# A change to a kernel

A Trainium2 kernel in Tile for eight cores. Each change is traced through the code before it is run; then its result is given, and at the end why.

## The inputs

From the reference program:

~~~python
kernel_name = 'mk_adj_preln_d4_adj_r2_753952'
~~~

The reference program's inputs, by name, type and shape, before any split over the cores:

~~~text
x: bfloat16 [1354, 256]
adj: bfloat16 [1354, 1354]
L0_gnn_Wq: bfloat16 [256, 256]
L0_gnn_bq: bfloat16 [256]
L0_gnn_Wk: bfloat16 [256, 256]
L0_gnn_bk: bfloat16 [256]
L0_gnn_Wv: bfloat16 [256, 256]
L0_gnn_bv: bfloat16 [256]
L1_gnn_W_sa: bfloat16 [256, 256]
L1_gnn_a_sa: bfloat16 [1, 512]
L1_gnn_W_gcnb: bfloat16 [256, 256]
L1_gnn_b_gcnb: bfloat16 [256]
L1_gnn_Wa: bfloat16 [1, 512]
L1_gnn_ba: bfloat16 [1]
L1_gnn_Wb: bfloat16 [1, 512]
L1_gnn_bb: bfloat16 [1]
L2_gnn_W: bfloat16 [256, 256]
L2_gnn_b: bfloat16 [256]
L3_gnn_W: bfloat16 [256, 256]
L3_gnn_U: bfloat16 [256, 256]
~~~

## The kernel

This version passes the check below. Parts that the changes do not touch are left out, as marked.

~~~python
import numpy as np
import ml_dtypes
import concourse.bass as bass
from concourse import mybir
BF = mybir.dt.bfloat16
F32 = mybir.dt.float32
AF = mybir.ActivationFunctionType
OP = mybir.AluOpType
AX = mybir.AxisListType
N, D, NC = 1354, 256, 8
Q = 170
NT = (96, 74)
WT = (96, 80)
NCH = (6, 5)
C0 = (0, 6)
C = 11
BIG = 1.0e30
VW = 258
BANKS = ((0, 3), (3, 3), (6, 3), (9, 2))
TBANKS = (((0, 5), (5, 5), (10, 1)), ((0, 6), (6, 5)))
ALL = [list(range(NC))]
def input_shard_spec():
    return {}
# ... lines 24 to 37 left out
def kernel(tc, ins, outs):
    with tc.manual_schedule():
        _body(tc, ins, outs)
def _body(tc, ins, outs):
# ... lines 42 to 50 left out
    def within(v, lo, hi):
        return nc.s_assert_within(v, lo, hi, skip_runtime_bounds_check_because=why)
# ... lines 53 to 55 left out
    with tc.sbuf_pool(name="sb", bufs=1) as sb, tc.psum_pool(name="ps", bufs=1) as ps:
        def S(shape, dt, name):
            return sb.tile(shape, dt, name=name)
        def bank(name, dt=F32):
            return ps.tile([128, 512 if dt == F32 else 1024], dt, name=name, tag="st", bufs=5)
        def small(name, dt=F32):
            return ps.tile([128, 512 if dt == F32 else 1024], dt, name=name, tag="sm", bufs=3)
        xt = S([96, 2, D], BF, "xt")
# ... lines 64 to 66 left out
        W = {}
        def wtile(nm):
            W[nm] = S([128, 2, D], BF, nm + "_s")
        def loadw(nm, eng):
            if nm not in W:
                wtile(nm)
            eng.dma_start(out=W[nm][:], in_=ins[nm][:, :].rearrange("(k p) f -> p k f", p=128))
        def loadr(nm, n, eng):
            W[nm] = S([1, n], BF, nm + "_s")
            src = ins[nm]
            src = src[:].unsqueeze(0) if len(src.shape) == 1 else src[:, :]
            eng.dma_start(out=W[nm][:], in_=src)
# ... lines 79 to 85 left out
        act.activation(warm_act[:, 0:1], warm_src[0:1, 0:1], AF.Exp)
        def warm(n, cols=512):
            w = small("warm")
            for _ in range(n):
                pe.matmul(w[:, 0:cols], warm_src[:, 0:128], warm_src[:, 0:cols], start=True, stop=True)
        loadw("L0_gnn_Wv", act)
        ident = S([128, 128], BF, "ident")
        onesb = S([128, 176], BF, "onesb")
# ... lines 94 to 100 left out
        ident2 = S([128, 128], BF, "ident2")
# ... lines 102 to 112 left out
        wcol = S([128, 3, 4], BF, "wcol")
# ... lines 114 to 119 left out
        ht = {i: S([128, 2, 176], BF, f"ht{i}") for i in (0, 1, 3)}
        gh = [[S([128, NCH[t], VW if i in (0, 3) else D], BF, f"gh{i}{t}") for t in range(2)] for i in range(4)]
        vn = {i: S([96, 2, D], BF, f"vn{i}") for i in (0, 3)}
        gt0 = [S([128, 2, NC, WT[t]], BF, f"gta{t}") for t in range(2)]
        gt3 = [S([128, 2, NC, WT[t]], BF, f"gtd{t}") for t in range(2)]
        go = [S([NT[t], NC, D], BF, f"go{t}") for t in range(2)]
        vn1 = S([96, 2, VW], BF, "vn1")
        gv1 = [S([128, NCH[t], VW], BF, f"gv1{t}") for t in range(2)]
# ... lines 128 to 141 left out
        with tc.collective(replica_groups=ALL, sems=16, shared_outs=shared) as cc:
            sem = list(cc.sems)
            nsem = [0]
            def send(dst, src, pattern, acquire, **sizes):
                s = sem[nsem[0]]
                nsem[0] += 1
                kw = {"sizes": sizes} if sizes else {}
                inc = cc.remote_dma_broadcast_einops(dst, src, remote_sem=s, repeat=pattern, **kw)
                return (s, inc, acquire)
            def send_all(calls):
                s = sem[nsem[0]]
                total, acquires = 0, []
                for f in calls:
                    i0 = nsem[0]
                    _, inc, acq = f()
                    nsem[0] = i0
                    total += inc
                    acquires += acq
                nsem[0] += 1
                return [(s, total, acquires)]
            def arrive(*tokens):
                for s, inc, acquire in tokens:
                    cc.wait_inc(s, inc, acquire=acquire)
            def send_rows(g, h, t):
                w = WT[t]
                return send(g[t][:, :, 0:D], h[0:w, t, :], "R (a c) f -> S (R a) c f", [g[t][:, :, 0:D]], a=16, c=NCH[t])
            def send_t(g, h, t):
                return send(g[t][:], h[:, :, t * 96:t * 96 + WT[t]], "R p k f -> S p k R f", [g[t][:]])
            def key_t(g, k, c):
                t = 0 if c < 6 else 1
                return g[t][:, k].rearrange("p r f -> p (r f)")[:, c - C0[t]::NCH[t]]
            def key_n(g, c):
                t = 0 if c < 6 else 1
                return g[t][:, c - C0[t]]
            def layernorm(i, src, pre, post, mid=None):
                st, mv, ve, rs, xc = [], [], [], [], []
                for t in range(2):
                    st.append(S([96, 6], F32, f"st{i}{t}"))
                    mv.append(S([96, 2], F32, f"mv{i}{t}"))
                    ve.append(S([96, 1], F32, f"ve{i}{t}"))
                    rs.append(S([96, 1], F32, f"rs{i}{t}"))
                    xc.append(S([96, D], F32, f"xc{i}{t}"))
                def stats(t):
                    dve.bn_stats(st[t][0:NT[t]], src[0:NT[t], t, :])
                def rstd(t):
                    n = NT[t]
                    dve.bn_aggr(mv[t][0:n], st[t][0:n])
                    dve.tensor_scalar(ve[t][0:n], mv[t][0:n, 1:2], 1e-5, None, OP.add)
                    pool.tensor_tensor(rs[t][0:n], ve[t][0:n], mhalf[0:n, 0:1], OP.pow)
                def center(t):
                    n = NT[t]
                    dve.tensor_scalar(xc[t][0:n], src[0:n, t, :], mv[t][0:n, 0:1], 0.0, OP.subtract, OP.max)
                pre(0)
                stats(0)
                rstd(0)
                center(0)
                pre(1)
                stats(1)
                act.mul(hn[i][0:96, 0, :], xc[0][:], rs[0][:])
                send0 = post(0)
                rstd(1)
                if send0:
                    send0()
                center(1)
                if mid:
                    mid(xc)
                dve.tensor_scalar(hn[i][0:74, 1, :], xc[1][0:74], rs[1][0:74], None, OP.mult)
                send1 = post(1)
                if send1:
                    send1()
                return xc, rs
            def transpose_own(i, t, eng):
                n = NT[t]
                pt = small(f"pt{i}{t}", BF)
                v = pt[:, 0:192].rearrange("p (k f) -> p k f", k=2)
                for k in range(2):
                    pe.transpose(v[:, k, 0:n], hn[i][0:n, t, k * 128:k * 128 + 128], ident[0:n, 0:n])
                dst = ht[i][:, :, t * 96:t * 96 + n]
                if eng is act:
                    act.copy(dst, v[:, :, 0:n])
                else:
                    dve.tensor_copy(dst, v[:, :, 0:n])
            def col_of(row_ap, n, p, off):
                for j in range(n):
                    pe.matmul(p[:, off + j:off + j + 1], row_ap[:, j * 128:(j + 1) * 128], onesb[0:1, 0:1],
                              start=True, stop=True, skip_group_check=True)
            def transpose_w(w, dst, tag):
                p = small(tag, BF)
                v = p[:, 0:512].rearrange("p (k f) -> p k f", k=2)
                for dk in range(2):
                    for ek in range(2):
                        pe.transpose(v[:, dk, ek * 128:ek * 128 + 128], w[:, ek, dk * 128:dk * 128 + 128], ident[:])
                act.copy(dst[:], v)
            def matw(lw, rw, dst, scale, tag):
                p = bank(tag)
                v = p[:].rearrange("p (k f) -> p k f", k=2)
                for dk in range(2):
                    for ek in range(2):
                        pe.matmul(v[:, dk, :], lw[:, ek, dk * 128:dk * 128 + 128], rw[:, ek, :],
                                  start=(dk == 0 and ek == 0), stop=(dk == 1 and ek == 1), skip_group_check=True)
                act.mul(dst[:], v, scale)
            def queries(m, hT, t, tag, eng, bias=None):
                n = NT[t]
                p = small(f"{tag}p{t}")
                v = p[:, 0:2 * n].rearrange("p (k f) -> p k f", k=2)
                g = S([128, 2, n], BF, f"{tag}{t}")
                for mk in range(2):
                    for k in range(2):
                        pe.matmul(v[:, mk, :], m[:, k, mk * 128:mk * 128 + 128], hT[:, k, t * 96:t * 96 + n],
                                  start=(mk == 0 and k == 0), stop=(k == 1), skip_group_check=True)
                if bias is None:
                    (act.copy if eng is act else dve.tensor_copy)(g[:], v)
                else:
                    for mk in range(2):
                        if eng is act:
                            act.activation(g[:, mk, :], v[:, mk, :], AF.Identity, bias=bias[:, mk:mk + 1])
                        else:
                            dve.tensor_scalar(g[:, mk, :], v[:, mk, :], bias[:, mk:mk + 1], None, OP.add)
                return g
            def values(i, w, t, eng):
                n = NT[t]
                p = small(f"vp{i}{t}")
                for k in range(2):
                    pe.matmul(p[0:n, 0:D], ht[i][:, k, t * 96:t * 96 + n], w[:, k, :], start=(k == 0), stop=(k == 1))
                (act.copy if eng is act else dve.tensor_copy)(vn[i][0:n, t, :], p[0:n, 0:D])
            Wq, Wk = W["L0_gnn_Wq"], W["L0_gnn_Wk"]
            m0 = S([128, 2, D], BF, "m0")
            matw(Wq, Wk, m0, 1.0 / 16.0, "m0p")
            wvT = S([128, 2, D], BF, "wvT")
            c0 = S([128, 2], F32, "c0")
            e_t0, e_h1, e_h2, e_t3 = [], [], [], []
            adjt = S([128, C, Q], BF, "adjt")
            def adj_blocks(t):
                n = NT[t]
                v = adjn[0:n, t, :].rearrange("p (r f) -> p r f", r=NC)
                dve.tensor_copy(adjb[0][0:n, t], v[:, :, 0:96])
                dve.tensor_copy(adjb[1][0:n, t, :, 0:74], v[:, :, 96:Q])
            adjp = [bank(f"adjp{b}", BF) for b in range(4)]
            def adj_tr(b, t):
                c_, nch = BANKS[b]
                n = NT[t]
                for j in range(nch):
                    kt = 0 if c_ + j < 6 else 1
                    src = adjb[kt][0:n, t].rearrange("p r f -> p (r f)")[:, c_ + j - C0[kt]::NCH[kt]]
                    pe.transpose(adjp[b][:, j * Q + t * 96:j * Q + t * 96 + n], src, ident[0:n, 0:n])
            def adj_evac(b, eng):
                c_, nch = BANKS[b]
                d = adjt[:, c_:c_ + nch, :]
                s = adjp[b][:, 0:nch * Q].rearrange("p (c f) -> p c f", f=Q)
                (act.copy if eng is act else dve.tensor_copy)(d, s)
            c0p = small("c0p")
            def post0(t):
                transpose_own(0, t, act)
                if t == 0:
                    warm(1)
                else:
                    adj_tr(2, 0)
                    adj_tr(3, 0)
                return lambda: e_t0.append(send_t(gt0, ht[0], t))
            def mid0(xc):
                adj_blocks(0)
                adj_tr(0, 0)
                adj_tr(1, 0)
                warm(1, 256)
# ... lines 306 to 312 left out
            adj_blocks(1)
            act.mul(c0[:], c0p[:, 0:2], 1.0 / 16.0)
            adj_tr(0, 1)
            adj_tr(1, 1)
            adj_evac(0, dve)
            adj_evac(1, act)
            g0 = [queries(m0, ht[0], 0, "g0", dve, c0)]
            adj_tr(2, 1)
            adj_tr(3, 1)
            adj_evac(2, dve)
            g0.append(queries(m0, ht[0], 1, "g0", act, c0))
            adj_evac(3, act)
            late = ("L1_gnn_W_gcnb", "L2_gnn_W", "L3_gnn_W", "L3_gnn_U")
            for nm in late:
                wtile(nm)
                pool.memset(W[nm][:, 0, 0:1], 0.0)
            adjc = S([128, 11, 176], BF, "adjc")
            pool.memset(adjc[:, :, 0:6], 0.0)
            pool.memset(adjc[:, :, 170:176], 1.0)
            pool.memset(adjc[:, 10, :], 0.0)
            diagt = S([128, C, Q], BF, "diagt")
            pool.memset(diagt[:, 0, 0:1], 0.0)
            pool.memset(wcol[:, :, 0:1], 0.0)
            for j, nm in enumerate(("L1_gnn_a_sa", "L1_gnn_Wa", "L1_gnn_Wb")):
# ... lines 337 to 355 left out
            pool.memset(srn[:], 0.0)
            def view(tile, t, nch):
                return tile[:, 0:nch * NT[t]].rearrange("p (c f) -> p c f", f=NT[t])
            def open_bank(tag, t, b, lhs, rhs, pads=False):
                c_, nch = TBANKS[t][b]
                n = NT[t]
                st = bank(f"{tag}{t}{b}")
                v = view(st, t, nch)
                pads = pads and c_ + nch > 6
                if pads:
                    pe.matmul(v, ident[:], padc[:, c_:c_ + nch].unsqueeze(2).to_broadcast([128, nch, n]),
                              start=True, stop=False, skip_group_check=True)
                pe.matmul(v, lhs[:], rhs[:, c_:c_ + nch, t * 96:t * 96 + n], start=not pads, stop=False, skip_group_check=True)
                return v
            def softmax(i, s, g, gt_e, between=None, idle=()):
                pm = [S([128, 3, NT[t]], BF, f"pm{i}{t}") for t in range(2)]
                nm = [S([NT[t], 1], BF, f"nm{i}{t}") for t in range(2)]
                et = [S([128, C, NT[t]], BF, f"et{i}{t}") for t in range(2)]
                def dots(t, b, j0=0):
                    c_, nch = TBANKS[t][b]
                    for j in range(j0, nch):
                        for k in range(2):
                            pe.matmul(s[t][b][:, j, :], key_t(gt, k, c_ + j), g[t][:, k, :],
                                      start=False, stop=(j == nch - 1 and k == 1), skip_group_check=True)
                def top(t, b):
                    dve.tensor_reduce(pm[t][:, b, :], s[t][b].rearrange("p c f -> p f c"), AX.X, OP.max)
                def flip(t):
                    p = small(f"mt{i}{t}", BF)
                    for b in range(2):
                        pe.transpose(p[0:NT[t], b * 128:b * 128 + 128], pm[t][:, b, :], ident[:])
                    return p
                def neg(t, p):
                    dve.tensor_reduce(nm[t][:], p[0:NT[t], 0:256], AX.X, OP.max, negate=True)
                def sub(t):
                    n = NT[t]
                    for b, (c_, nch) in enumerate(TBANKS[t]):
                        pe.matmul(s[t][b], nm[t][:].to_broadcast([n, 128]),
                                  ident[0:n, 0:n].unsqueeze(1).to_broadcast([n, nch, n]),
                                  start=False, stop=True, skip_group_check=True)
                    for b, (c_, nch) in enumerate(TBANKS[t]):
                        act.activation(et[t][:, c_:c_ + nch, :], s[t][b], AF.Exp)
                gt, e_t = gt_e
                idle = list(idle) + [None] * 4
                run = lambda f: f() if f else None
                arrive(e_t[0])
                dots(0, 0)
                top(0, 0)
                if between:
                    between[2]()
                    between[0]()
                else:
                    dots(1, 0)
                    top(1, 0)
                arrive(e_t[1])
                dots(0, 2)
                dve.tensor_tensor(pm[0][:, 0, :], s[0][2][:, 0, :], pm[0][:, 0, :], OP.max)
                dots(0, 1)
                top(0, 1)
                if between:
                    between[1]()
                    dots(1, 0)
                    top(1, 0)
                dots(1, 1)
                run(idle[0])
                p0 = flip(0)
                if not between:
                    top(1, 1)
                neg(0, p0)
                if between:
                    top(1, 1)
                run(idle[1])
                if not between:
                    p1 = flip(1)
                    neg(1, p1)
                sub(0)
                if between:
                    p1 = flip(1)
                    neg(1, p1)
                run(idle[2])
                sub(1)
                return et
            def rowsum(tag, et, t):
                p = small(tag)
                for c in range(C):
                    pe.matmul(p[0:NT[t], 0:1], et[:, c, :], onesb[:, 0:1], start=(c == 0), stop=(c == C - 1), skip_group_check=True)
                return p
            def gather(p, g, w, chunks, n, q0=0):
                v = p[:, 0:2 * n].rearrange("p (k f) -> p k f", k=2)
                for c in chunks:
                    for k in range(2):
                        pe.matmul(v[:, k, :], key_n(g, c)[:, k * 128:k * 128 + 128], w[:, c, q0:q0 + n],
                                  start=(c == 0 and k == 0), stop=(c == C - 1), skip_group_check=True)
                return v
            def evac(v, n, name, eng):
                u = S([128, 2, n], BF, name)
                (act.copy if eng is act else dve.tensor_copy)(u[:], v)
                return u
            def attend(p, et, g, t, width):
                n = NT[t]
                for c in range(C):
                    pe.matmul(p[0:n, 0:width], et[t][:, c, :], key_n(g, c)[:, 0:width],
                              start=(c == 0), stop=(c == C - 1), skip_group_check=True)
            def attend_t(tag, p, et, g, den, eng):
                n = NT[1]
                v = gather(small(f"{tag}p"), g, et[1], range(C), n)
                dp = rowsum(f"{tag}d", den[1], 1)
                u = evac(v, n, tag, eng)
                for k in range(2):
                    pe.matmul(p[0:n, k * 128:k * 128 + 128], u[:, k, :], ident[:], start=(k == 0), stop=(k == 1), skip_group_check=True)
                return dp[0:n, 0:1]
            def project(p, u, w, t, start=True):
                n = NT[t]
                for k in range(2):
                    pe.matmul(p[0:n, 0:D], u[:, k, :], w[:, k, :], start=(start and k == 0), stop=(k == 1), skip_group_check=True)
            s0 = [[None] * 3, [None] * 2]
            s0[0][0] = open_bank("s0", 0, 0, ident2, adjt, True)
            def values0():
                values(0, wvT, 0, dve)
                values(0, wvT, 1, act)
                e_h0.extend(send_all([lambda t=t: send_rows(gh[0], vn[0], t) for t in range(2)]))
            def between0():
                s0[0][2] = open_bank("s0", 0, 2, ident2, adjt, True)
                s0[0][1] = open_bank("s0", 0, 1, ident2, adjt, True)
            def between1():
                s0[1][0] = open_bank("s0", 1, 0, ident2, adjt, True)
                s0[1][1] = open_bank("s0", 1, 1, ident2, adjt, True)
            wsT = S([128, 2, D], BF, "wsT")
            whl = S([128, 2, 2], BF, "whl")
            wrb = S([96, D], F32, "wrb")
            wlr_p = []
            def weights1a():
                transpose_w(W["L1_gnn_W_sa"], wsT, "wsp")
            def weights1b():
                p = small("wlrp")
                for k in range(2):
                    pe.matmul(p[0:96, 0:D], wcol[:, 0, 2 + k:3 + k].to_broadcast([128, 96]), wsT[:, k, :],
                              start=(k == 0), stop=(k == 1), skip_group_check=True)
                for m in range(2):
                    for k in range(2):
                        pe.matmul(p[:, D + m:D + m + 1], wsT[:, k, m * 128:m * 128 + 128], wcol[:, 0, k:k + 1],
                                  start=(k == 0), stop=(k == 1), skip_group_check=True)
                wlr_p.append(p)
            e_h0 = []
            bvp = small("bvp")
            xb = S([96, 2, D], F32, "xb")
            def bias_v():
                pe.matmul(bvp[0:96, 0:D], onesb[0:1, 0:96], W["L0_gnn_bv"][:, :], start=True, stop=True)
            et0 = softmax(0, s0, g0, (gt0, e_t0), (between0, between1, values0),
                          [weights1a, bias_v, lambda: (weights1b(), warm(1, 256))])
            for t in range(2):
                dve.tensor_tensor(xb[0:NT[t], t, :], bvp[0:NT[t], 0:D], xt[0:NT[t], t, :], OP.add)
            dve.tensor_scalar(whl[:, 0, :], wlr_p[0][:, D:D + 2], 0.99, None, OP.mult)
            dve.tensor_scalar(wrb[:], wlr_p[0][0:96, 0:D], -0.99, None, OP.mult)
            dve.scalar_tensor_tensor(whl[:, 1, :], wlr_p[0][:, D:D + 2], 0.99, whl[:, 0, :], OP.mult, OP.subtract)
            m1 = S([128, C, Q], BF, "m1")
            dve.tensor_scalar(m1[:], adjt[:], 0.0, BIG, OP.is_equal, OP.mult)
            at = S([128, C, Q], BF, "at")
            dve.tensor_scalar(at[:], adjt[:], 0.0, None, OP.not_equal)
            gb_r = S([1, 2], BF, "gb_r")
            wg = S([128, 4, 2], BF, "wg")
            arrive(*e_h0)
            x1 = S([96, 2, D], F32, "x1")
            rd0 = S([96, 2], F32, "rd0")
            o0 = [bank("o00"), bank("o01")]
            attend(o0[0], et0, gh[0], 0, D + 1)
            den0 = [o0[0][0:96, D:D + 1], attend_t("u01", o0[1], et0, gh[0], et0, act)]
            act.copy(gb_r[:, 0:1], W["L1_gnn_ba"][:])
            act.copy(gb_r[:, 1:2], W["L1_gnn_bb"][:])
            act.copy(wg[:], wcol[:, 1:3, :].rearrange("p w j -> p j w"))
            def pre1(t):
                n = NT[t]
                dve.reciprocal(rd0[0:n, t:t + 1], den0[t])
                dve.scalar_tensor_tensor(x1[0:n, t, :], o0[t][0:n, 0:D], rd0[0:n, t:t + 1], xb[0:n, t, :], OP.mult, OP.add)
            def post1(t):
                e_h1.append(send_rows(gh[1], hn[1], t))
                transpose_own(1, t, act)
                if t == 0:
                    slope(t)
            slb = bank("slb")
            def slope(t):
                n = NT[t]
                for hl in range(2):
                    for k in range(2):
                        pe.matmul(slb[:, t * 96:t * 96 + n], whl[:, hl, k:k + 1].to_broadcast([128, 128]), ht[1][:, k, t * 96:t * 96 + n],
                                  start=(hl == 0 and k == 0), stop=(hl == 1 and k == 1), skip_group_check=True)
            dot_s = S([96, D], F32, "dot_s")
            def dot_r(t, x):
                n = NT[t]
                dve.scalar_tensor_tensor(dot_s[0:n, :], x[0:n], 1.0, wrb[0:n, :], OP.mult, OP.mult, accum_out=dr[0:n, t:t + 1])
            cnt_p = small("cntp")
            for c in range(C):
                pe.matmul(cnt_p[0:1, 0:Q], onesb[:, 0:1], at[:, c, :], start=(c == 0), stop=(c == C - 1), skip_group_check=True)
            cnt = S([1, 2, 176], F32, "cnt")
            pool.memset(cnt[:], 1.0)
            b2f = S([1, D], F32, "b2f")
            pool.tensor_copy(b2f[:], W["L2_gnn_b"][:])
            pb = bank("pb")
            for t in range(2):
                n = NT[t]
                pe.matmul(pb[0:n, t * D:t * D + D], onesb[0:1, 0:n], W["L1_gnn_b_gcnb"][:, :], start=(t == 0), stop=False, skip_group_check=True)
            act.copy(cnt[0:1, 0, 0:Q], cnt_p[0:1, 0:Q])
            warm(3)
            xc1, rs1 = layernorm(1, x1, pre1, post1, lambda xc: dot_r(1, xc[1]))
            dot_r(0, xc1[0])
            for t in (1, 0):
                n = NT[t]
                dve.tensor_tensor(srn[0:n, t:t + 1], dr[0:n, t:t + 1], rs1[t][0:n], OP.mult)
            e_s = send_all([lambda t=t: send(gsr[t][:], srn[0:WT[t], t:t + 1], "R (a c) f -> S (R a) c f", [gsr[t][:]], a=16, c=NCH[t])
                            for t in range(2)])
            tt_p = bank("ttp")
            arrive(e_h1[0])
            gather(tt_p, gh[1], adjt, range(0, 3), Q)
            slope(1)
            act.activation(er[:], srn[:], AF.Exp, scale=1.0 / 99.0)
# ... lines 570 to 580 left out
            def s3_bank(b):
                c_, nch = BANKS[b]
                dve.scalar_tensor_tensor(s3[:, c_:c_ + nch, :], diagt[:, c_:c_ + nch, :], pid16[:, 0:1],
                                         adjt[:, c_:c_ + nch, :], OP.is_equal, OP.add)
# ... lines 585 to 592 left out
            wk = S([128, C, Q], F32, "wk")
            et1 = S([128, C, Q], BF, "et1")
            gth = S([96, 4], F32, "gth")
            el = S([96, 2], F32, "el")
            def span(x, t, b):
                c_, nch = TBANKS[t][b]
                return x[t][:, c_:c_ + nch, :]
            arrive(*e_s)
            pa = [bank("pa0"), bank("pa1")]
            def attend1(chunks):
                for c in chunks:
                    for t in range(2):
                        n = NT[t]
                        pe.matmul(pa[t][0:n, 0:D + 1], et1[:, c, t * 96:t * 96 + n], key_n(gv1, c)[:, 0:D + 1],
                                  start=(c == 0), stop=(c == C - 1), skip_group_check=True)
            def scores1(b):
                c_, nch = BANKS[b]
                for c in range(c_, c_ + nch):
                    kt = 0 if c < 6 else 1
                    dve.scalar_tensor_tensor(wk[:, c, :], slb[:, 0:Q], gsr[kt][:, c - C0[kt], :], m1[:, c, :], OP.subtract, OP.max)
            def exp1(b):
                c_, nch = BANKS[b]
                act.activation(et1[:, c_:c_ + nch, :], wk[:, c_:c_ + nch, :], AF.Exp, scale=-1.0)
            for b in range(4):
                scores1(b)
# ... lines 618 to 621 left out
            for t in range(2):
                n = NT[t]
                for k in range(2):
                    pe.matmul(gate_p[0:n, t * 4 + 2:t * 4 + 3], ht[1][:, k, t * 96:t * 96 + n], whl[:, 0, k:k + 1],
                              start=(t == 0 and k == 0), stop=(k == 1), skip_group_check=True)
                pe.matmul(gate_p[0:n, t * 4:t * 4 + 2], onesb[0:1, 0:n], gb_r[:], start=False, stop=False, skip_group_check=True)
                for k in range(2):
                    pe.matmul(gate_p[0:n, t * 4:t * 4 + 2], ht[1][:, k, t * 96:t * 96 + n], wg[:, 2 + k, :],
                              start=False, stop=False, skip_group_check=True)
            arrive(e_v1[0])
            attend1(range(0, 3))
            for t in range(2):
                n = NT[t]
                for k in range(2):
                    pe.matmul(gate_p[0:n, t * 4:t * 4 + 2], tt[:, k, t * 96:t * 96 + n], wg[:, k, :],
                              start=False, stop=(k == 1), skip_group_check=True)
            attend1(range(3, 6))
            for t in range(2):
                n = NT[t]
                for k in range(2):
                    pe.matmul(pb[0:n, t * D:t * D + D], tt[:, k, t * 96:t * 96 + n], W["L1_gnn_W_gcnb"][:, k, :],
                              start=False, stop=(k == 1), skip_group_check=True)
            exp1(2)
            for t in range(2):
                n = NT[t]
                dve.tensor_scalar(gth[0:n, 2 * t:2 * t + 1], gate_p[0:n, 4 * t:4 * t + 1], -60.0, None, OP.max)
                act.activation(gth[0:n, 2 * t:2 * t + 1], gth[0:n, 2 * t:2 * t + 1], AF.Exp, scale=-1.0)
                act.activation(gth[0:n, 2 * t + 1:2 * t + 2], gate_p[0:n, 4 * t + 1:4 * t + 2], AF.Tanh, scale=0.5)
                act.activation(el[0:n, t:t + 1], gate_p[0:n, 4 * t + 2:4 * t + 3], AF.Exp, scale=1.0 / 99.0)
            exp1(3)
            for t in range(2):
                n = NT[t]
                dve.tensor_scalar(gth[0:n, 2 * t:2 * t + 1], gth[0:n, 2 * t:2 * t + 1], 1.0, None, OP.add)
                dve.tensor_scalar(gth[0:n, 2 * t + 1:2 * t + 2], gth[0:n, 2 * t + 1:2 * t + 2], 0.5, 0.5, OP.mult, OP.add)
                dve.tensor_scalar(el[0:n, t:t + 1], el[0:n, t:t + 1], 1e-5, None, OP.mult)
            yb = S([96, 2, D], F32, "yb")
            y1 = S([96, 2, D], F32, "y1")
            th = [S([96, D], F32, f"th{t}") for t in range(2)]
            x2 = S([96, 2, D], F32, "x2")
            ca = S([96, 2], F32, "ca")
            def y_b(t):
                n = NT[t]
                dve.tensor_scalar(yb[0:n, t, :], pb[0:n, t * D:t * D + D], gth[0:n, 2 * t + 1:2 * t + 2], None, OP.mult)
            def scale_a(pa):
                for t in range(2):
                    n = NT[t]
                    dve.tensor_scalar(ca[0:n, t:t + 1], pa[t][0:n, D:D + 1], el[0:n, t:t + 1], gth[0:n, 2 * t:2 * t + 1], OP.add, OP.mult)
                for t in range(2):
                    dve.reciprocal(ca[0:NT[t], t:t + 1], ca[0:NT[t], t:t + 1])
            def y_a(t, pa):
                n = NT[t]
                dve.scalar_tensor_tensor(y1[0:n, t, :], pa[0:n, 0:D], ca[0:n, t:t + 1], yb[0:n, t, :], OP.mult, OP.add)
                act.activation(th[t][0:n, :], y1[0:n, t, :], AF.Tanh, scale=0.5)
            arrive(e_v1[1])
            attend1(range(6, C))
            for t in range(2):
                y_b(t)
            scale_a(pa)
            for t in range(2):
                y_a(t, pa[t])
            def pre2(t):
                n = NT[t]
                dve.scalar_tensor_tensor(x2[0:n, t, :], th[t][0:n, :], 0.5, x1h[0:n, t, :], OP.mult, OP.add)
            def post2(t):
                e_h2.append(send_rows(gh[2], hn[2], t))
            deg_p = bank("degp")
            for c in range(11):
                pe.matmul(deg_p[0:1, 0:Q], onesb[:, 0:1], ac[:, c, 6:176], start=(c == 0), stop=(c == 10), skip_group_check=True)
            act.copy(cnt[0:1, 1, 0:Q], deg_p[0:1, 0:Q])
            w3T = S([128, 2, D], BF, "w3T")
            transpose_w(W["L3_gnn_W"], w3T, "w3p")
# ... lines 693 to 723 left out
            def pre3(t):
                n = NT[t]
                dve.scalar_tensor_tensor(x3[0:n, t, :], o2[t][0:n, 0:D], rdeg[0:n, t:t + 1], x2[0:n, t, :], OP.mult, OP.add)
            g3 = []
            def post3(t):
                transpose_own(3, t, act)
                if t == 0:
                    s3b[1].append(open_bank("s3", 1, 1, ident, nb3))
                    warm(1, 256)
                g3.append(queries(m3, ht[3], t, "g3", act if t == 0 else dve))
                if t == 0:
                    warm(1)
                return lambda: e_t3.append(send_t(gt3, ht[3], t))
            s3b = [[open_bank("s3", 0, b, ident, nb3) for b in range(3)], [open_bank("s3", 1, 0, ident, nb3)]]
            warm(4)
            layernorm(3, x3, pre3, post3)
            values(3, W["L3_gnn_W"], 0, act)
            values(3, W["L3_gnn_W"], 1, act)
            e_h3 = send_all([lambda t=t: send_rows(gh[3], vn[3], t) for t in range(2)])
            et3 = softmax(3, s3b, g3, (gt3, e_t3), None, [lambda: warm(1), lambda: warm(1), lambda: warm(1)])
            es3 = [S([128, C, NT[t]], BF, f"es3{t}") for t in range(2)]
            for t in range(2):
                for b, (c_, nch) in enumerate(TBANKS[t]):
                    dve.tensor_tensor(span(es3, t, b), span(et3, t, b), s3[:, c_:c_ + nch, t * 96:t * 96 + NT[t]], OP.mult)
            arrive(*e_h3)
            rd3 = S([96, 2], F32, "rd3")
            o3 = [bank("o30"), bank("o31")]
            den30 = rowsum("den30", et3[0], 0)
            attend(o3[0], es3, gh[3], 0, D)
            den3 = [den30[0:96, 0:1], attend_t("u31", o3[1], es3, gh[3], et3, act)]
            e_y = []
# ... lines 755 to 767 left out
~~~

## The check

Each version is built for the chip and then run in the instruction-level simulator with its race detector on. The run must end, and the outputs must be finite and agree with the reference within bounds. A version can fail by a data race, a semaphore race, a deadlock, NaN or inf, wrong values, a read of memory that it has not written, or a refusal by the build. The simulator fills memory that was never written with NaN and refuses most reads of bytes that still belong to an earlier tile. Tile gives a tile its slot at its first write; tiles of one tag take their slots in the order in which the code first writes them, while other ready work may be reordered; a deadlock over slots is found when the kernel is built. The race detector takes semaphore waits and drains, with what follows from them, as order. Queue order serves between TensorE's matmuls and transposes, except in the row-tile case below; on another engine it does not order a compute instruction's write after an earlier compute instruction's read, whatever the distance. It also counts as data races, when nothing orders them, two engines on one PSUM bank and 32-partition quadrant, reads included; two matmuls from different row tiles of one tiling mode into one bank and quadrant; and two Pool instructions in which different Q7 cores both read or both write the same 16 partitions, the cores being counted from each operand's start partition. A wait on an engine's compute instruction covers its earlier compute instructions. Most reads of SBUF or PSUM bytes last written under another tensor's name are refused, padding included.

## Change 1, to the kernel above

~~~diff
--- before.py
+++ after.py
@@ -258,12 +258,14 @@
                         else:
                             dve.tensor_scalar(g[:, mk, :], v[:, mk, :], bias[:, mk:mk + 1], None, OP.add)
                 return g
-            def values(i, w, t, eng):
-                n = NT[t]
-                p = small(f"vp{i}{t}")
-                for k in range(2):
-                    pe.matmul(p[0:n, 0:D], ht[i][:, k, t * 96:t * 96 + n], w[:, k, :], start=(k == 0), stop=(k == 1))
-                (act.copy if eng is act else dve.tensor_copy)(vn[i][0:n, t, :], p[0:n, 0:D])
+            def values(i, w, t, p):
+                n = NT[t]
+                for k in range(2):
+                    pe.matmul(p[0:n, t * D:t * D + D], ht[i][:, k, t * 96:t * 96 + n], w[:, k, :],
+                              start=(t == 0 and k == 0), stop=(k == 1), skip_group_check=True)
+            def values_out(i, t, p, eng):
+                n = NT[t]
+                (act.copy if eng is act else dve.tensor_copy)(vn[i][0:n, t, :], p[0:n, t * D:t * D + D])
             Wq, Wk = W["L0_gnn_Wq"], W["L0_gnn_Wk"]
             m0 = S([128, 2, D], BF, "m0")
             matw(Wq, Wk, m0, 1.0 / 16.0, "m0p")
@@ -321,7 +323,13 @@
             adj_tr(3, 1)
             adj_evac(2, dve)
             g0.append(queries(m0, ht[0], 1, "g0", act, c0))
+            vp0 = small("vp0")
+            for t in range(2):
+                values(0, wvT, t, vp0)
             adj_evac(3, act)
+            for t in range(2):
+                values_out(0, t, vp0, act)
+            e_h0 = send_all([lambda t=t: send_rows(gh[0], vn[0], t) for t in range(2)])
             late = ("L1_gnn_W_gcnb", "L2_gnn_W", "L3_gnn_W", "L3_gnn_U")
             for nm in late:
                 wtile(nm)
@@ -367,18 +375,20 @@
                               start=True, stop=False, skip_group_check=True)
                 pe.matmul(v, lhs[:], rhs[:, c_:c_ + nch, t * 96:t * 96 + n], start=not pads, stop=False, skip_group_check=True)
                 return v
-            def softmax(i, s, g, gt_e, between=None, idle=()):
-                pm = [S([128, 3, NT[t]], BF, f"pm{i}{t}") for t in range(2)]
+            def softmax(i, s, g, gt):
+                pm = [S([128, 2, NT[t]], BF, f"pm{i}{t}") for t in range(2)]
                 nm = [S([NT[t], 1], BF, f"nm{i}{t}") for t in range(2)]
                 et = [S([128, C, NT[t]], BF, f"et{i}{t}") for t in range(2)]
-                def dots(t, b, j0=0):
+                def dots(t, b, j0=0, j1=9):
                     c_, nch = TBANKS[t][b]
-                    for j in range(j0, nch):
+                    for j in range(j0, min(j1, nch)):
                         for k in range(2):
                             pe.matmul(s[t][b][:, j, :], key_t(gt, k, c_ + j), g[t][:, k, :],
                                       start=False, stop=(j == nch - 1 and k == 1), skip_group_check=True)
                 def top(t, b):
                     dve.tensor_reduce(pm[t][:, b, :], s[t][b].rearrange("p c f -> p f c"), AX.X, OP.max)
+                def fold():
+                    dve.tensor_tensor(pm[0][:, 0, :], s[0][2][:, 0, :], pm[0][:, 0, :], OP.max)
                 def flip(t):
                     p = small(f"mt{i}{t}", BF)
                     for b in range(2):
@@ -392,48 +402,10 @@
                         pe.matmul(s[t][b], nm[t][:].to_broadcast([n, 128]),
                                   ident[0:n, 0:n].unsqueeze(1).to_broadcast([n, nch, n]),
                                   start=False, stop=True, skip_group_check=True)
+                def exp(t):
                     for b, (c_, nch) in enumerate(TBANKS[t]):
                         act.activation(et[t][:, c_:c_ + nch, :], s[t][b], AF.Exp)
-                gt, e_t = gt_e
-                idle = list(idle) + [None] * 4
-                run = lambda f: f() if f else None
-                arrive(e_t[0])
-                dots(0, 0)
-                top(0, 0)
-                if between:
-                    between[2]()
-                    between[0]()
-                else:
-                    dots(1, 0)
-                    top(1, 0)
-                arrive(e_t[1])
-                dots(0, 2)
-                dve.tensor_tensor(pm[0][:, 0, :], s[0][2][:, 0, :], pm[0][:, 0, :], OP.max)
-                dots(0, 1)
-                top(0, 1)
-                if between:
-                    between[1]()
-                    dots(1, 0)
-                    top(1, 0)
-                dots(1, 1)
-                run(idle[0])
-                p0 = flip(0)
-                if not between:
-                    top(1, 1)
-                neg(0, p0)
-                if between:
-                    top(1, 1)
-                run(idle[1])
-                if not between:
-                    p1 = flip(1)
-                    neg(1, p1)
-                sub(0)
-                if between:
-                    p1 = flip(1)
-                    neg(1, p1)
-                run(idle[2])
-                sub(1)
-                return et
+                return et, dots, top, fold, flip, neg, sub, exp
             def rowsum(tag, et, t):
                 p = small(tag)
                 for c in range(C):
@@ -450,9 +422,9 @@
                 u = S([128, 2, n], BF, name)
                 (act.copy if eng is act else dve.tensor_copy)(u[:], v)
                 return u
-            def attend(p, et, g, t, width):
-                n = NT[t]
-                for c in range(C):
+            def attend(p, et, g, t, width, chunks=range(C)):
+                n = NT[t]
+                for c in chunks:
                     pe.matmul(p[0:n, 0:width], et[t][:, c, :], key_n(g, c)[:, 0:width],
                               start=(c == 0), stop=(c == C - 1), skip_group_check=True)
             def attend_t(tag, p, et, g, den, eng):
@@ -467,58 +439,70 @@
                 n = NT[t]
                 for k in range(2):
                     pe.matmul(p[0:n, 0:D], u[:, k, :], w[:, k, :], start=(start and k == 0), stop=(k == 1), skip_group_check=True)
+            def open0(t, b):
+                s0[t][b] = open_bank("s0", t, b, ident2, adjt, True)
             s0 = [[None] * 3, [None] * 2]
-            s0[0][0] = open_bank("s0", 0, 0, ident2, adjt, True)
-            def values0():
-                values(0, wvT, 0, dve)
-                values(0, wvT, 1, act)
-                e_h0.extend(send_all([lambda t=t: send_rows(gh[0], vn[0], t) for t in range(2)]))
-            def between0():
-                s0[0][2] = open_bank("s0", 0, 2, ident2, adjt, True)
-                s0[0][1] = open_bank("s0", 0, 1, ident2, adjt, True)
-            def between1():
-                s0[1][0] = open_bank("s0", 1, 0, ident2, adjt, True)
-                s0[1][1] = open_bank("s0", 1, 1, ident2, adjt, True)
             wsT = S([128, 2, D], BF, "wsT")
             whl = S([128, 2, 2], BF, "whl")
             wrb = S([96, D], F32, "wrb")
-            wlr_p = []
-            def weights1a():
-                transpose_w(W["L1_gnn_W_sa"], wsT, "wsp")
-            def weights1b():
-                p = small("wlrp")
-                for k in range(2):
-                    pe.matmul(p[0:96, 0:D], wcol[:, 0, 2 + k:3 + k].to_broadcast([128, 96]), wsT[:, k, :],
-                              start=(k == 0), stop=(k == 1), skip_group_check=True)
-                for m in range(2):
-                    for k in range(2):
-                        pe.matmul(p[:, D + m:D + m + 1], wsT[:, k, m * 128:m * 128 + 128], wcol[:, 0, k:k + 1],
-                                  start=(k == 0), stop=(k == 1), skip_group_check=True)
-                wlr_p.append(p)
-            e_h0 = []
-            bvp = small("bvp")
             xb = S([96, 2, D], F32, "xb")
-            def bias_v():
-                pe.matmul(bvp[0:96, 0:D], onesb[0:1, 0:96], W["L0_gnn_bv"][:, :], start=True, stop=True)
-            et0 = softmax(0, s0, g0, (gt0, e_t0), (between0, between1, values0),
-                          [weights1a, bias_v, lambda: (weights1b(), warm(1, 256))])
-            for t in range(2):
-                dve.tensor_tensor(xb[0:NT[t], t, :], bvp[0:NT[t], 0:D], xt[0:NT[t], t, :], OP.add)
-            dve.tensor_scalar(whl[:, 0, :], wlr_p[0][:, D:D + 2], 0.99, None, OP.mult)
-            dve.tensor_scalar(wrb[:], wlr_p[0][0:96, 0:D], -0.99, None, OP.mult)
-            dve.scalar_tensor_tensor(whl[:, 1, :], wlr_p[0][:, D:D + 2], 0.99, whl[:, 0, :], OP.mult, OP.subtract)
+            at = S([128, C, Q], BF, "at")
             m1 = S([128, C, Q], BF, "m1")
-            dve.tensor_scalar(m1[:], adjt[:], 0.0, BIG, OP.is_equal, OP.mult)
-            at = S([128, C, Q], BF, "at")
-            dve.tensor_scalar(at[:], adjt[:], 0.0, None, OP.not_equal)
             gb_r = S([1, 2], BF, "gb_r")
             wg = S([128, 4, 2], BF, "wg")
-            arrive(*e_h0)
             x1 = S([96, 2, D], F32, "x1")
             rd0 = S([96, 2], F32, "rd0")
-            o0 = [bank("o00"), bank("o01")]
-            attend(o0[0], et0, gh[0], 0, D + 1)
-            den0 = [o0[0][0:96, D:D + 1], attend_t("u01", o0[1], et0, gh[0], et0, act)]
+            pool.tensor_scalar(m1[:], adjt[:], 0.0, BIG, OP.is_equal, OP.mult)
+            open0(0, 0)
+            et0, dots, top, fold, flip, neg, sub, exp = softmax(0, s0, g0, gt0)
+            arrive(e_t0[0])
+            dots(0, 0)
+            top(0, 0)
+            dve.tensor_scalar(at[:], adjt[:], 0.0, None, OP.not_equal)
+            open0(0, 2)
+            open0(0, 1)
+            arrive(e_t0[1])
+            dots(0, 2)
+            fold()
+            dots(0, 1)
+            top(0, 1)
+            open0(1, 0)
+            open0(1, 1)
+            dots(1, 0, 0, 3)
+            f0 = flip(0)
+            neg(0, f0)
+            dots(1, 0, 3)
+            top(1, 0)
+            dots(1, 1)
+            top(1, 1)
+            sub(0)
+            exp(0)
+            transpose_w(W["L1_gnn_W_sa"], wsT, "wsp")
+            f1 = flip(1)
+            neg(1, f1)
+            bvp = small("bvp")
+            pe.matmul(bvp[0:96, 0:D], onesb[0:1, 0:96], W["L0_gnn_bv"][:, :], start=True, stop=True)
+            for t in range(2):
+                dve.tensor_tensor(xb[0:NT[t], t, :], bvp[0:NT[t], 0:D], xt[0:NT[t], t, :], OP.add)
+            arrive(*e_h0)
+            o0 = [bank("o00"), None]
+            attend(o0[0], et0, gh[0], 0, D + 1, range(0, 6))
+            sub(1)
+            exp(1)
+            attend(o0[0], et0, gh[0], 0, D + 1, range(6, C))
+            o0[1] = bank("o01")
+            den0 = [o0[0][0:96, D:D + 1], None]
+            wp = small("wlrp")
+            for k in range(2):
+                pe.matmul(wp[0:96, 0:D], wcol[:, 0, 2 + k:3 + k].to_broadcast([128, 96]), wsT[:, k, :],
+                          start=(k == 0), stop=(k == 1), skip_group_check=True)
+            for m in range(2):
+                for k in range(2):
+                    pe.matmul(wp[:, D + m:D + m + 1], wsT[:, k, m * 128:m * 128 + 128], wcol[:, 0, k:k + 1],
+                              start=(k == 0), stop=(k == 1), skip_group_check=True)
+            den0[1] = attend_t("u01", o0[1], et0, gh[0], et0, act)
+            act.mul(whl[:, 0, :], wp[:, D:D + 2], 0.99)
+            act.mul(wrb[:], wp[0:96, 0:D], -0.99)
             act.copy(gb_r[:, 0:1], W["L1_gnn_ba"][:])
             act.copy(gb_r[:, 1:2], W["L1_gnn_bb"][:])
             act.copy(wg[:], wcol[:, 1:3, :].rearrange("p w j -> p j w"))
@@ -553,9 +537,12 @@
             for t in range(2):
                 n = NT[t]
                 pe.matmul(pb[0:n, t * D:t * D + D], onesb[0:1, 0:n], W["L1_gnn_b_gcnb"][:, :], start=(t == 0), stop=False, skip_group_check=True)
-            act.copy(cnt[0:1, 0, 0:Q], cnt_p[0:1, 0:Q])
             warm(3)
-            xc1, rs1 = layernorm(1, x1, pre1, post1, lambda xc: dot_r(1, xc[1]))
+            def mid1(xc):
+                dve.scalar_tensor_tensor(whl[:, 1, :], wp[:, D:D + 2], 0.99, whl[:, 0, :], OP.mult, OP.subtract)
+                dot_r(1, xc[1])
+                act.copy(cnt[0:1, 0, 0:Q], cnt_p[0:1, 0:Q])
+            xc1, rs1 = layernorm(1, x1, pre1, post1, mid1)
             dot_r(0, xc1[0])
             for t in (1, 0):
                 n = NT[t]
@@ -599,12 +586,16 @@
                 return x[t][:, c_:c_ + nch, :]
             arrive(*e_s)
             pa = [bank("pa0"), bank("pa1")]
-            def attend1(chunks):
+            def attend1(t, chunks):
+                n = NT[t]
                 for c in chunks:
-                    for t in range(2):
-                        n = NT[t]
-                        pe.matmul(pa[t][0:n, 0:D + 1], et1[:, c, t * 96:t * 96 + n], key_n(gv1, c)[:, 0:D + 1],
-                                  start=(c == 0), stop=(c == C - 1), skip_group_check=True)
+                    pe.matmul(pa[t][0:n, 0:D + 1], et1[:, c, t * 96:t * 96 + n], key_n(gv1, c)[:, 0:D + 1],
+                              start=(c == 0), stop=(c == C - 1), skip_group_check=True)
+            def branch_b(t):
+                n = NT[t]
+                for k in range(2):
+                    pe.matmul(pb[0:n, t * D:t * D + D], tt[:, k, t * 96:t * 96 + n], W["L1_gnn_W_gcnb"][:, k, :],
+                              start=False, stop=(k == 1), skip_group_check=True)
             def scores1(b):
                 c_, nch = BANKS[b]
                 for c in range(c_, c_ + nch):
@@ -628,32 +619,32 @@
                 for k in range(2):
                     pe.matmul(gate_p[0:n, t * 4:t * 4 + 2], ht[1][:, k, t * 96:t * 96 + n], wg[:, 2 + k, :],
                               start=False, stop=False, skip_group_check=True)
-            arrive(e_v1[0])
-            attend1(range(0, 3))
             for t in range(2):
                 n = NT[t]
                 for k in range(2):
                     pe.matmul(gate_p[0:n, t * 4:t * 4 + 2], tt[:, k, t * 96:t * 96 + n], wg[:, k, :],
                               start=False, stop=(k == 1), skip_group_check=True)
-            attend1(range(3, 6))
-            for t in range(2):
-                n = NT[t]
-                for k in range(2):
-                    pe.matmul(pb[0:n, t * D:t * D + D], tt[:, k, t * 96:t * 96 + n], W["L1_gnn_W_gcnb"][:, k, :],
-                              start=False, stop=(k == 1), skip_group_check=True)
+            arrive(e_v1[0])
+            attend1(0, range(0, 6))
+            branch_b(0)
+            attend1(1, range(0, 6))
             exp1(2)
+            exp1(3)
             for t in range(2):
                 n = NT[t]
                 dve.tensor_scalar(gth[0:n, 2 * t:2 * t + 1], gate_p[0:n, 4 * t:4 * t + 1], -60.0, None, OP.max)
-                act.activation(gth[0:n, 2 * t:2 * t + 1], gth[0:n, 2 * t:2 * t + 1], AF.Exp, scale=-1.0)
                 act.activation(gth[0:n, 2 * t + 1:2 * t + 2], gate_p[0:n, 4 * t + 1:4 * t + 2], AF.Tanh, scale=0.5)
                 act.activation(el[0:n, t:t + 1], gate_p[0:n, 4 * t + 2:4 * t + 3], AF.Exp, scale=1.0 / 99.0)
-            exp1(3)
-            for t in range(2):
-                n = NT[t]
+            for t in range(2):
+                n = NT[t]
+                act.activation(gth[0:n, 2 * t:2 * t + 1], gth[0:n, 2 * t:2 * t + 1], AF.Exp, scale=-1.0)
+            for t in range(2):
+                n = NT[t]
+                dve.tensor_scalar(gth[0:n, 2 * t + 1:2 * t + 2], gth[0:n, 2 * t + 1:2 * t + 2], 0.5, 0.5, OP.mult, OP.add)
+            for t in range(2):
+                n = NT[t]
+                dve.tensor_scalar(el[0:n, t:t + 1], el[0:n, t:t + 1], 1e-5, None, OP.mult)
                 dve.tensor_scalar(gth[0:n, 2 * t:2 * t + 1], gth[0:n, 2 * t:2 * t + 1], 1.0, None, OP.add)
-                dve.tensor_scalar(gth[0:n, 2 * t + 1:2 * t + 2], gth[0:n, 2 * t + 1:2 * t + 2], 0.5, 0.5, OP.mult, OP.add)
-                dve.tensor_scalar(el[0:n, t:t + 1], el[0:n, t:t + 1], 1e-5, None, OP.mult)
             yb = S([96, 2, D], F32, "yb")
             y1 = S([96, 2, D], F32, "y1")
             th = [S([96, D], F32, f"th{t}") for t in range(2)]
@@ -662,22 +653,22 @@
             def y_b(t):
                 n = NT[t]
                 dve.tensor_scalar(yb[0:n, t, :], pb[0:n, t * D:t * D + D], gth[0:n, 2 * t + 1:2 * t + 2], None, OP.mult)
-            def scale_a(pa):
-                for t in range(2):
-                    n = NT[t]
-                    dve.tensor_scalar(ca[0:n, t:t + 1], pa[t][0:n, D:D + 1], el[0:n, t:t + 1], gth[0:n, 2 * t:2 * t + 1], OP.add, OP.mult)
-                for t in range(2):
-                    dve.reciprocal(ca[0:NT[t], t:t + 1], ca[0:NT[t], t:t + 1])
+            def scale_a(t, pa):
+                n = NT[t]
+                dve.tensor_scalar(ca[0:n, t:t + 1], pa[0:n, D:D + 1], el[0:n, t:t + 1], gth[0:n, 2 * t:2 * t + 1], OP.add, OP.mult)
+                dve.reciprocal(ca[0:n, t:t + 1], ca[0:n, t:t + 1])
             def y_a(t, pa):
                 n = NT[t]
                 dve.scalar_tensor_tensor(y1[0:n, t, :], pa[0:n, 0:D], ca[0:n, t:t + 1], yb[0:n, t, :], OP.mult, OP.add)
                 act.activation(th[t][0:n, :], y1[0:n, t, :], AF.Tanh, scale=0.5)
             arrive(e_v1[1])
-            attend1(range(6, C))
+            attend1(0, range(6, C))
+            branch_b(1)
+            attend1(1, range(6, C))
             for t in range(2):
                 y_b(t)
-            scale_a(pa)
-            for t in range(2):
+            for t in range(2):
+                scale_a(t, pa[t])
                 y_a(t, pa[t])
             def pre2(t):
                 n = NT[t]
@@ -737,10 +728,34 @@
             s3b = [[open_bank("s3", 0, b, ident, nb3) for b in range(3)], [open_bank("s3", 1, 0, ident, nb3)]]
             warm(4)
             layernorm(3, x3, pre3, post3)
-            values(3, W["L3_gnn_W"], 0, act)
-            values(3, W["L3_gnn_W"], 1, act)
+            vp3 = small("vp3")
+            for t in range(2):
+                values(3, W["L3_gnn_W"], t, vp3)
+                values_out(3, t, vp3, act)
             e_h3 = send_all([lambda t=t: send_rows(gh[3], vn[3], t) for t in range(2)])
-            et3 = softmax(3, s3b, g3, (gt3, e_t3), None, [lambda: warm(1), lambda: warm(1), lambda: warm(1)])
+            et3, dots, top, fold, flip, neg, sub, exp = softmax(3, s3b, g3, gt3)
+            arrive(e_t3[0])
+            dots(0, 0)
+            top(0, 0)
+            dots(1, 0)
+            top(1, 0)
+            arrive(e_t3[1])
+            dots(0, 2)
+            fold()
+            dots(0, 1)
+            top(0, 1)
+            dots(1, 1)
+            warm(1)
+            f0 = flip(0)
+            top(1, 1)
+            neg(0, f0)
+            warm(1)
+            f1 = flip(1)
+            neg(1, f1)
+            sub(0)
+            exp(0)
+            sub(1)
+            exp(1)
             es3 = [S([128, C, NT[t]], BF, f"es3{t}") for t in range(2)]
             for t in range(2):
                 for b, (c_, nch) in enumerate(TBANKS[t]):
~~~

### Trace

1. The hunks, in order.
 - `values`: takes a shared "sm" tile `p`, columns `t * D`; `values_out` evacuates it.
 - After `g0`: tile `vp0`, the writes of `vn[0]`, and the `gh[0]` send move here.
 - `softmax`: returns closures; `pm` goes from 3 to 2 rows; `exp` is split from `sub`; `dots` gains `j1`.
 - `attend`: gains `chunks`.
 - Layer 0 main line: written out flat; `m1` moves to Pool; `wlrp` becomes `wp`; `whl[:, 0]` and `wrb` move to ACT; the write of `whl[:, 1, :]` is removed here.
 - `mid1`: holds the write of `whl[:, 1, :]`, `dot_r(1)` and the `cnt` copy.
 - Layer 1: `attend1` per t, `branch_b`, reordered gate operations, `scale_a` per t.
 - Layer 3: `vp3` and a flat softmax.

2. Shared value bank. For t=0, k=0 `start=True` writes 96 partitions, columns 0 to 255. The Trainium skill's PSUM page says this clears the bits of the whole 2 KiB bank on the written quadrants, 0 to 95. For t=1 the matmul has `start=False`, 74 rows rounded to 96 and columns 256 to 511. Those bits are clear, so k=0 overwrites and k=1 adds. Does t=1 disturb t=0? The columns are disjoint and only one start is issued. For `vp3` the ACT read of t=0 falls between PE writes to one bank, but both are accesses of one tile and Tile serializes that pair. The sums hold.

3. Inputs of `vp0`. `ht[0]` for both t is written by `transpose_own(0, t, act)` before `queries`. The writer of `wvT` is in a left-out part, so its place relative to the new reader cannot be checked. `vn[0]` rows 74 to 79 of t=1 are sent through `h[0:w, t, :]` with w=80; their initial write is also not printed. Neither is used for the verdict.

4. Softmax rows. `top(0,0)` writes `pm[0][:, 0]`, `fold` merges bank 2's one chunk into it, and `top(0,1)` writes `pm[0][:, 1]`. `flip` reads b=0 and 1 only, so dropping row 2 leaves no unwritten read. For t=1, `dots(1, 0, 0, 3)` runs j=0..2 and `dots(1, 0, 3)` runs j=3..5; `min(9, 6)` is 6, so every chunk of bank (1,0) is visited once. `top(1, 0)` follows. `f1` comes after `top(1, 1)`. This ordering is complete.

5. "st" slots in layer 0. Five score banks are opened: (0,0), (0,2), (0,1), (1,0), (1,1). `o00` is the sixth; `exp(0)` precedes it and ends the use of three banks. `exp(0)` needs `sub(0)`, which needs `neg(0, f0)`, and none of these needs `o00`. `attend` runs chunks 0..5 with start at c=0, then `sub(1)` on other banks, then 6..10 with stop at c=10. No cycle appears.

6. New operands. `pool.tensor_scalar(m1[:], adjt[:], ...)` has both operands in SBUF, so GpSimd's lack of PSUM access does not matter. `act.mul(whl[:, 0, :], wp[:, D:D + 2], 0.99)` and `act.mul(wrb[:], ...)` read PSUM and write SBUF, which ScalarE may do. `wp` columns 256 and 257 are written by the m loop before these reads; its second group's start clears bits in the bank but leaves the finished data of columns 0 to 255.

7. "sm" slots around layer 1. Order of first writes: `wlrp`, `u01p`, `u01d`, `cntp`, the `warm(3)` tile, `pt10`. `wp` now lives to `mid1`, `cntp` also to `mid1`, and `u01d` to `pre1(1)`. With `u01p` freed by its evacuation, `cntp` can take that slot. The `warm(3)` tile then finds three live tiles. Can it be served? `pre1(1)` on DVE reads `den0[1]`, `o0[1]` and `xb`, none of which depends on that warm, so `u01d` is released and PE continues. `pt10` follows once the warm is done. If slots were instead handed out in strict rotation, `cntp` would ask for the slot of `wp`, which is held until `mid1`. Allocation from a free pool gives no such cycle.

8. The moved write of `whl[:, 1, :]`. Before the change it stood ahead of `layernorm(1, ...)`. Now it is the first line of `mid1`. Who reads it? `slope` has `for hl in range(2)` and passes `whl[:, hl, k:k + 1].to_broadcast([128, 128])` as the stationary operand, so hl=1 reads `whl[:, 1, 0]` and `whl[:, 1, 1]`. When is it called? `post1` holds `if t == 0: slope(t)`, unchanged. Inside `layernorm` the order is `pre(0)`, `stats(0)`, `rstd(0)`, `center(0)`, `pre(1)`, `stats(1)`, `act.mul`, `send0 = post(0)`, `rstd(1)`, `center(1)`, then `if mid: mid(xc)`. So `slope(0)` is issued before `mid1`.

9. Does anything close this? `whl = S([128, 2, 2], BF, "whl")` is a fresh SBUF tile from a `bufs=1` pool, created in printed lines. Between creation and `post(0)` its only write is `whl[:, 0, :]`, and no memset touches row 1. Dependencies follow the traced order: the read precedes the write, so the later DVE write is held behind the matmul, not the other way round. For t=0 the hl=0 pair, k=0,1, reads good data; the hl=1 pair reads bytes never written on all 128 partitions. `slope(1)` is issued after `mid1` and is sound.

10. Consequence and the rest. `slb[:, 0:96]` takes its values from that read, and `scores1` reads `slb[:, 0:Q]`. In the later hunks `attend1` covers chunks 0..5 and 6..10 for each t, `branch_b` runs once for each t before `y_b`, and each `gth` and `el` column is written before its use. The flat layer 3 issues the same dots and tops as before. No earlier fault is found there.

11. Weighing. The certain fault is `slope(0)` reading `whl[:, 1, :]` ahead of its first write, on every schedule that keeps the traced dependencies. The slot cycle of step 7 is only possible. The forecast is a failure by a read of memory that was never written.

Verdict before the run: it reads memory that it has not written, or goes out of bounds (chance of passing: 3 in 100).

### Result

The version read memory that it had not written, or went out of bounds.

~~~text
concourse.bass_interp.WorkerFailure: Worker process crashed during simulation: 1 (exit code 1), 2 (exit code 1), 3 (exit code 1), 4 (exit code 1), 5 (exit code 1), 6 (exit code 1), 7 (exit code 1), 8 (exit code 1)
Worker 1 raised RuntimeError: Attempt to read data for sbuf tensor whl_357 (id: 85) accessed memory that's uninitialized
(The other workers' errors are in this exception's `raised`, and on stderr.)
~~~

## Trying a fix

Steps 8 and 9 found this fault: `whl_357` is the tile `whl`, whose row `whl[:, 1, :]` the `slope(0)` matmuls read before `mid1` first writes it. The main line must write that row before `layernorm(1, ...)`; id 85 and the worker numbers only identify the tile and the cores.

~~~diff
--- before.py
+++ after.py
@@ -504,4 +504,5 @@
             act.mul(whl[:, 0, :], wp[:, D:D + 2], 0.99)
             act.mul(wrb[:], wp[0:96, 0:D], -0.99)
+            dve.scalar_tensor_tensor(whl[:, 1, :], wp[:, D:D + 2], 0.99, whl[:, 0, :], OP.mult, OP.subtract)
             act.copy(gb_r[:, 0:1], W["L1_gnn_ba"][:])
             act.copy(gb_r[:, 1:2], W["L1_gnn_bb"][:])
@@ -540,5 +541,4 @@
             warm(3)
             def mid1(xc):
-                dve.scalar_tensor_tensor(whl[:, 1, :], wp[:, D:D + 2], 0.99, whl[:, 0, :], OP.mult, OP.subtract)
                 dot_r(1, xc[1])
                 act.copy(cnt[0:1, 0, 0:Q], cnt_p[0:1, 0:Q])
~~~

Both rows of `whl` are now written before either call of `slope`, and the same residual is computed from `wp` and `whl[:, 0, :]`. No tile is added, and `wp` ends its use before `layernorm`, which eases the three "sm" slots. What remains is a second fault hidden behind the first, in the early `gh[0]` send, the Pool write of `m1`, or the reordered layer 1, partly resting on left-out lines. That risk is modest. Chance of passing: 85 in 100.

The patched version passed the check.

The pass confirms that writing `whl[:, 1, :]` before `layernorm(1, ...)` suffices; the patched version was not run on a chip. It cures the fault, since `slope(0)` now reads the computed residual. It gives up only the placement of that write behind the steps of `layernorm` that come before `mid(xc)`. The head of `post1` at t=0, ahead of `slope(t)`, would also serve. The other hunks are not proven one by one.

## Why change 1 failed

The deciding rule is the check's own: a matmul's read of memory never written is refused. Tile keeps the traced order of a read and a later write, so the write in `mid1` could not come to the aid of an earlier reader. Before the change the write stood ahead of the `layernorm` call, which protected both calls of `slope`.

A chip would be harmed too: `slope(0)` would add a product with leftover SBUF bytes into `slb[:, 0:96]`, which `scores1` reads. No chip run was made.

The trace in hindsight. The forecast was right; steps 8 and 9 decided it. Step 7 holds: `wp`, `u01d` and `cntp` fill the three slots of `bufs=3`, and `pre1(1)` frees `u01d` without waiting for the `warm(3)` tile. The failing version itself settles the slot cycle left open there, since a deadlock over slots is found at the build and this version reached the simulator. Step 3 left open the left-out lines for `wvT` and `vn[0]`; the pass of the patched version settles both, since those lines are unchanged.

To carry over. When a tile's write is moved into a callback, follow the calling function's order and check that every reader, in the other callbacks (such as an early `post(0)`) and in the main line, comes after it; check each part of the tile that is written separately.
